# A change to a kernel

A Trainium2 kernel in raw Bass. Each change is traced through the code before it is run; then its result is given, and at the end why.

## The inputs

From the reference program:

~~~python
kernel_name = 'mk_cond_resid_d1_seqx_r4_f2d16c'
_drawn_inputs = setup_inputs
def setup_inputs(seed: int=0):
    np.random.seed(seed)
    _w = jnp.asarray
    def _rec_inputs():
        import jax
        import jax.numpy as jnp
        _rk = jax.random.key(seed)
        x = -0.000125 + 0.9999 * jax.random.normal(jax.random.fold_in(_rk, 1), (8, 512, 256), jnp.float32)
        _lenS = 512 - jax.random.randint(jax.random.fold_in(_rk, 7), (8,), 0, max(1, 512 // 4) + 1, jnp.int32)
        _lenS2 = 512 - jax.random.randint(jax.random.fold_in(_rk, 8), (8,), 0, max(1, 512 // 4) + 1, jnp.int32)
        cond_1024 = -0.00493535 + 1.00056 * jax.random.normal(jax.random.fold_in(_rk, 11), (8, 256), jnp.float32)
        return (x, cond_1024)
    x, cond_1024 = _rec_inputs()
    def _L0_cond_setup():
        import jax, jax.numpy as jnp
        import numpy as np
        INPUT_DIM = 256
        LATENT_DIM = 256
        key = jax.random.key(seed)
        ks = jax.random.split(key, 8)
        B, T = (64, 128)
        concat_dim = INPUT_DIM + LATENT_DIM
        s = lambda fan_in: 1.0 / np.sqrt(fan_in)
        return {'x': jax.random.normal(ks[0], (B, T, INPUT_DIM), dtype=jnp.float32), 'h0': jax.random.normal(ks[1], (B, LATENT_DIM), dtype=jnp.float32), 'w_W': jax.random.uniform(ks[2], (concat_dim, 2 * LATENT_DIM), jnp.float32, -s(concat_dim), s(concat_dim)), 'w_b': jax.random.uniform(ks[3], (2 * LATENT_DIM,), jnp.float32, -s(concat_dim), s(concat_dim)), 'wx_W': jax.random.uniform(ks[4], (INPUT_DIM, LATENT_DIM), jnp.float32, -s(INPUT_DIM), s(INPUT_DIM)), 'wx_b': jax.random.uniform(ks[5], (LATENT_DIM,), jnp.float32, -s(INPUT_DIM), s(INPUT_DIM)), 'wh_W': jax.random.uniform(ks[6], (LATENT_DIM, LATENT_DIM), jnp.float32, -s(LATENT_DIM), s(LATENT_DIM)), 'wh_b': jax.random.uniform(ks[7], (LATENT_DIM,), jnp.float32, -s(LATENT_DIM), s(LATENT_DIM))}
    _L0_cond_all = _L0_cond_setup()
    _L0_cond_in = {k: v for k, v in _L0_cond_all.items() if k in ('w_W', 'w_b', 'wx_W', 'wx_b', 'wh_W', 'wh_b')}
    del _L0_cond_all
    return {'x': x, 'cond_1024': cond_1024, 'L0_cond_w_W': _L0_cond_in['w_W'], 'L0_cond_w_b': _L0_cond_in['w_b'], 'L0_cond_wx_W': _L0_cond_in['wx_W'], 'L0_cond_wx_b': _L0_cond_in['wx_b'], 'L0_cond_wh_W': _L0_cond_in['wh_W'], 'L0_cond_wh_b': _L0_cond_in['wh_b']}
def setup_inputs(seed=0):
    import zlib
    import numpy as np
    out = dict(_drawn_inputs(seed))
    spreads = {}
    factors = {'L0_cond_w_b': 8.0, 'L0_cond_wh_b': 3.805}
    for name, (base, spread) in spreads.items():
        noise = np.random.default_rng([zlib.crc32(name.encode()), seed]).standard_normal(out[name].shape)
        drawn = base * np.exp(spread * noise) if base else spread * noise
        out[name] = jnp.asarray(drawn.astype(out[name].dtype))
    for name, factor in factors.items():
        out[name] = (out[name] * factor).astype(out[name].dtype)
    return out
~~~

## The kernel

This version passes the check below.

~~~python
import concourse.bass as bass
from concourse import mybir
from contextlib import ExitStack
def gated_recurrence(nc, x, h0, w_state, w_input, bias, out):
    fp32 = mybir.dt.float32
    bf16 = mybir.dt.bfloat16
    ALU = mybir.AluOpType
    ACT = mybir.ActivationFunctionType
    AX = mybir.AxisListType
    P = 128
    B = h0.shape[2]
    KC = h0.shape[1]
    G = KC * B
    T = x.shape[1] // G
    PARTS = 3
    GATES = w_state.shape[2] // (KC * P)
    R, Z, C = range(GATES)
    BIASES = GATES + 1
    HIDDEN, CANDIDATE = 2, 3
    SLOTS = PARTS + 1
    GROUP = 4
    BLOCK = 2 * GROUP
    NB = T // BLOCK
    ctx = ExitStack()
    with ctx:
        def sb(name, shape, dt):
            return ctx.enter_context(nc.sbuf_tensor(name, shape, dt))
        def pb(name):
            return ctx.enter_context(nc.psum_tensor(name, [P, 512], fp32))
        def sem(name):
            return ctx.enter_context(nc.semaphore(name))
        X = sb("X", [P, NB + 1, BLOCK * G], fp32)
        xsplit = sb("xsplit", [P, 2, PARTS, GROUP * G], fp32)
        wi32 = sb("wi32", [P, KC, GATES * KC * P], fp32)
        ws32 = sb("ws32", [P, KC, GATES * KC * P], fp32)
        wi = sb("wi", [P, PARTS, KC, GATES * KC * P], bf16)
        ws = sb("ws", [P, PARTS, KC, GATES * KC * P], bf16)
        bias32 = sb("bias32", [P, BIASES * KC * P], fp32)
        bparts = sb("bparts", [P, PARTS, BIASES * KC * P], bf16)
        brows = sb("brows", [P, BIASES * KC * P], bf16)
        ones = sb("ones", [P, GROUP * B], bf16)
        hist = sb("hist", [P, 2, PARTS, 2 * G], fp32)
        h0_sb = sb("h0_sb", [P, G], fp32)
        reset_row = sb("reset_row", [P, SLOTS * G], fp32)
        update_row = sb("update_row", [P, 2 * G], fp32)
        mix_row = sb("mix_row", [P, 2 * G], fp32)
        update = sb("update", [P, G], fp32)
        warm = sb("warm", [P, 1], fp32)
        bank_r = [pb(f"bank_r{i}") for i in range(2)]
        bank_z = [pb(f"bank_z{i}") for i in range(2)]
        bank_c = [pb(f"bank_c{i}") for i in range(2)]
        bank_rm = pb("bank_rm")
        reset_sum, memory = bank_rm[:, 0:G], bank_rm[:, 2 * G:(2 + SLOTS) * G]
        bank_zs = pb("bank_zs")
        update_sum = bank_zs[:, 0:G]
        wi_in, ws_in, small_in = sem("wi_in"), sem("ws_in"), sem("small_in")
        x_first_in, x_rest_in = sem("x_first_in"), sem("x_rest_in")
        warm_zeroed = sem("warm_zeroed")
        bias_zeroed = sem("bias_zeroed")
        rows_zeroed = sem("rows_zeroed")
        consts_ready = sem("consts_ready")
        bias_steps = sem("bias_steps")
        first_ready, rest_ready = sem("first_ready"), sem("rest_ready")
        second_ready, third_ready = sem("second_ready"), sem("third_ready")
        input_copied = sem("input_copied")
        input_mid = sem("input_mid")
        input_split = sem("input_split")
        state_ready = sem("state_ready")
        mid_ready = sem("mid_ready")
        low_ready = sem("low_ready")
        reset_summed = sem("reset_summed")
        update_summed = sem("update_summed")
        reset_reduced = sem("reset_reduced")
        update_reduced = sem("update_reduced")
        update_ready = sem("update_ready")
        memory_ready = sem("memory_ready")
        y_ready = sem("y_ready")
        memory_operands = sem("memory_operands")
        state_operands = sem("state_operands")
        y_out = sem("y_out")
        block = ctx.enter_context(nc.Block())
        def state(q, part=0):
            return hist[:, q, part, 1::2]
        def state_upper(q, part):
            return hist[:, q, part, :].bitcast(bf16)[:, 3::4]
        def upper(words):
            return words.bitcast(bf16)[:, 1::2]
        def part_sums(bank, s4):
            return bank[:, s4 * PARTS * G:(s4 + 1) * PARTS * G].rearrange("p (k c) -> p k c", k=PARTS)
        def memory_sums(par, s4):
            return bank_c[par][:, s4 * SLOTS * G:(s4 + 1) * SLOTS * G]
        @block.sync
        def _(sp):
            def load_x(a, b, loaded):
                sp.dma_start(X[:, a:b, :], x[:, a * BLOCK * G:b * BLOCK * G].rearrange(
                    "p (n c) -> p n c", c=BLOCK * G)).then_inc(loaded, 16)
            load_x(0, 1, x_first_in)
            sp.dma_start(wi32[:, :, :], w_input).then_inc(wi_in, 16)
            sp.dma_start(ws32[:, :, :], w_state).then_inc(ws_in, 16)
            load_x(1, NB // 2, x_rest_in)
            load_x(NB // 2, NB, x_rest_in)
            with sp.Fori(0, NB) as n:
                sp.wait_ge(y_ready, n * BLOCK + BLOCK)
                sp.dma_start(out[:, bass.ds(n * (BLOCK * G), BLOCK * G)],
                             X[:, bass.ds(n, 1), :].rearrange("p a c -> p (a c)")).then_inc(y_out, 16)
            sp.wait_ge(y_out, 16 * NB)
        @block.gpsimd
        def _(pool):
            nc.gpsimd.memset(warm[:, :], 0.0).then_inc(warm_zeroed, 1)
            nc.gpsimd.memset(bias32[:, :], 0.0).then_inc(bias_zeroed, 1)
            nc.gpsimd.memset(brows[:, :], 0.0).then_inc(rows_zeroed, 1)
            nc.gpsimd.memset(reset_row[:, :], 1.0).then_inc(rows_zeroed, 1)
            nc.gpsimd.memset(update_row[:, :], 0.0).then_inc(consts_ready, 1)
            nc.gpsimd.memset(ones[:, :], 1.0).then_inc(consts_ready, 1)
            nc.gpsimd.memset(X[:, NB, :], 0.0).then_inc(consts_ready, 1)
            pool.wait_ge(rows_zeroed, 2)
            nc.gpsimd.memset(reset_row[:, 0::SLOTS], 0.0).then_inc(consts_ready, 1)
            pool.wait_ge(small_in, 16 * (1 + PARTS))
            nc.gpsimd.tensor_copy(bparts[:, 0, :], bias32[:, :]).then_inc(bias_steps, 1)
            pool.wait_ge(bias_steps, 1)
            nc.gpsimd.tensor_tensor(bias32[:, :], bias32[:, :], bparts[:, 0, :], ALU.subtract).then_inc(bias_steps, 1)
            pool.wait_ge(bias_steps, 2)
            nc.gpsimd.tensor_copy(bparts[:, 1, :], bias32[:, :]).then_inc(bias_steps, 1)
            pool.wait_ge(bias_steps, 3)
            nc.gpsimd.tensor_tensor(bparts[:, 2, :], bias32[:, :], bparts[:, 1, :], ALU.subtract).then_inc(bias_steps, 1)
            pool.wait_ge(bias_steps, 4)
            for i in range(PARTS):
                nc.gpsimd.tensor_copy(brows[32 * i:32 * i + 1, :], bparts[32 * i:32 * i + 1, i, :]
                                      ).then_inc(consts_ready, 1)
            with pool.Fori(0, NB) as n:
                for s in range(BLOCK):
                    pool.wait_ge(low_ready, n * BLOCK + (s + 2))
                    y = X[:, bass.ds(n, 1), s * G:(s + 1) * G].rearrange("p a c -> p (a c)")
                    nc.gpsimd.tensor_tensor(y, y, state(1 - s % 2), ALU.add).then_inc(y_ready, 1)
        CONSTS = 4 + PARTS
        pieces = [(w32[:, kc, :], [w[:, i, kc, :] for i in range(PARTS)]) for w32, w in ((wi32, wi), (ws32, ws))
                  for kc in range(KC)]
        @block.scalar
        def _(act):
            act.dma_start(h0_sb[:, :], h0.rearrange("p k b -> p (k b)")).then_inc(small_in, 16)
            act.wait_ge(bias_zeroed, 1)
            for i in range(PARTS):
                act.dma_start(bias32[32 * i:32 * i + 1, :], bias).then_inc(small_in, 16)
            act.wait_ge(warm_zeroed, 1)
            nc.scalar.activation(warm[:, :], warm[:, :], ACT.Sigmoid)
            act.wait_ge(x_first_in, 16)
            for g in range(2):
                nc.scalar.activation(xsplit[:, g, 0, :], X[:, 0, g * GROUP * G:(g + 1) * GROUP * G],
                                     ACT.Copy).then_inc(input_copied, 1)
            for k in range(len(pieces) + 1):
                if k < len(pieces):
                    words, parts = pieces[k]
                    if k % KC == 0:
                        act.wait_ge(ws_in if k else wi_in, 16)
                    nc.scalar.activation(parts[0], words, ACT.Copy).then_inc(first_ready, 1)
                if k >= 1:
                    words, parts = pieces[k - 1]
                    act.wait_ge(rest_ready, k)
                    nc.scalar.activation(parts[1], words, ACT.Copy).then_inc(second_ready, 1)
            act.wait_ge(x_rest_in, 32)
            act.wait_ge(consts_ready, CONSTS)
            with act.Fori(0, NB) as n:
                for s in range(BLOCK):
                    q, par, s4 = s % 2, s // GROUP, s % GROUP
                    if s >= 1:
                        act.wait_ge(y_ready, n * BLOCK + s)
                    if s4 == 1:
                        nc.scalar.activation(
                            xsplit[:, par, 0, :],
                            X[:, bass.ds(n + 1, 1), par * GROUP * G:(par + 1) * GROUP * G].rearrange("p a c -> p (a c)"),
                            ACT.Copy)
                    act.wait_ge(reset_reduced, n * BLOCK + (s + 1))
                    nc.scalar.activation(reset_row[:, SLOTS - 1::SLOTS], reset_sum, ACT.Sigmoid
                                         ).then_inc(memory_operands, 1)
                    act.wait_ge(update_reduced, n * BLOCK + (s + 1))
                    nc.scalar.activation(update[:, :], update_sum, ACT.Sigmoid).then_inc(update_ready, 1)
                    nc.scalar.activation(update_row[:, 1::2], update_sum, ACT.Sigmoid, scale=-1.0)
                    act.wait_ge(memory_ready, n * BLOCK + (s + 1))
                    nc.scalar.activation(mix_row[:, 0::2], memory[:, SLOTS - 1::SLOTS], ACT.Tanh
                                         ).then_inc(state_operands, 1)
        @block.vector
        def _(dve):
            dve.wait_ge(small_in, 16 * (1 + PARTS))
            nc.vector.tensor_copy(state(0), h0_sb[:, :]).then_inc(state_ready, 1)
            dve.wait_ge(state_ready, 1)
            nc.vector.tensor_tensor(state(0, 1), state(0), state_upper(0, 0), ALU.subtract).then_inc(mid_ready, 1)
            dve.wait_ge(mid_ready, 1)
            nc.vector.tensor_tensor(state(0, 2), state(0, 1), state_upper(0, 1), ALU.subtract).then_inc(low_ready, 1)
            for g in range(2):
                dve.wait_ge(input_copied, g + 1)
                nc.vector.tensor_tensor(xsplit[:, g, 1, :], xsplit[:, g, 0, :], upper(xsplit[:, g, 0, :]),
                                        ALU.subtract).then_inc(input_mid, 1)
                dve.wait_ge(input_mid, g + 1)
                nc.vector.tensor_tensor(xsplit[:, g, 2, :], xsplit[:, g, 1, :], upper(xsplit[:, g, 1, :]),
                                        ALU.subtract).then_inc(input_split, 1)
            for k in range(len(pieces) + 1):
                if k < len(pieces):
                    words, parts = pieces[k]
                    dve.wait_ge(first_ready, k + 1)
                    nc.vector.tensor_tensor(words, words, parts[0], ALU.subtract).then_inc(rest_ready, 1)
                if k >= 1:
                    words, parts = pieces[k - 1]
                    dve.wait_ge(second_ready, k)
                    nc.vector.tensor_tensor(parts[2], words, parts[1], ALU.subtract).then_inc(third_ready, 1)
            with dve.Fori(0, NB) as n:
                for s in range(BLOCK):
                    q, par, s4, new = s % 2, s // GROUP, s % GROUP, 1 - s % 2
                    two_a_step = dve.snap(n * (2 * BLOCK) + 2 * (s + 1))
                    dve.wait_ge(reset_summed, n * BLOCK + (s + 1))
                    nc.vector.tensor_reduce(reset_sum, part_sums(bank_r[par], s4).rearrange("p k c -> p c k"),
                                            AX.X, ALU.add).then_inc(reset_reduced, 1)
                    dve.wait_ge(update_summed, n * BLOCK + (s + 1))
                    nc.vector.tensor_reduce(update_sum, part_sums(bank_z[par], s4).rearrange("p k c -> p c k"),
                                            AX.X, ALU.add).then_inc(update_reduced, 1)
                    dve.wait_ge(memory_operands, two_a_step)
                    nc.vector.tensor_tensor_scan(memory, reset_row[:, :], memory_sums(par, s4), 0.0,
                                                 ALU.mult, ALU.add).then_inc(memory_ready, 1)
                    dve.wait_ge(update_ready, n * BLOCK + (s + 1))
                    nc.vector.tensor_tensor(mix_row[:, 1::2], update[:, :], state(q), ALU.mult
                                            ).then_inc(state_operands, 1)
                    dve.wait_ge(state_operands, two_a_step)
                    nc.vector.tensor_tensor_scan(hist[:, new, 0, :], update_row[:, :], mix_row[:, :], 0.0,
                                                 ALU.mult, ALU.add).then_inc(state_ready, 1)
                    dve.wait_ge(state_ready, n * BLOCK + (s + 2))
                    nc.vector.tensor_tensor(state(new, 1), state(new), state_upper(new, 0),
                                            ALU.subtract).then_inc(mid_ready, 1)
                    dve.wait_ge(mid_ready, n * BLOCK + (s + 2))
                    nc.vector.tensor_tensor(state(new, 2), state(new, 1), state_upper(new, 1),
                                            ALU.subtract).then_inc(low_ready, 1)
                    if s4 == 1:
                        nc.vector.tensor_tensor(xsplit[:, par, 1, :], xsplit[:, par, 0, :],
                                                upper(xsplit[:, par, 0, :]), ALU.subtract)
                    if s4 == 2:
                        nc.vector.tensor_tensor(xsplit[:, par, 2, :], xsplit[:, par, 1, :],
                                                upper(xsplit[:, par, 1, :]), ALU.subtract)
        @block.tensor
        def _(pe):
            def weights(w, part, kc, gate, o):
                c = (gate * KC + o) * P
                return w[:, part, kc, c:c + P]
            def state_parts(q, n, kc):
                return hist[:, q, 0:n, :].bitcast(bf16)[:, :, 3 + 4 * B * kc:4 * B * (kc + 1):4]
            def input_part(g, part, kc):
                words = xsplit[:, g, part, :].rearrange("p (t k b) -> p t k b", k=KC, b=B)[:, :, kc, :]
                return words.bitcast(bf16)[:, :, 1::2]
            def step_sums(gate, par, s4, n, o):
                if gate == C:
                    return memory_sums(par, s4).rearrange("p (o b k) -> p o k b", o=KC, k=SLOTS)[:, o, 0:n, :]
                return part_sums((bank_r, bank_z)[gate][par], s4)[:, 0:n, o * B:(o + 1) * B]
            def group_sums(bias_of, par, o):
                if bias_of in (HIDDEN, CANDIDATE):
                    v = bank_c[par][:, 0:GROUP * SLOTS * G].rearrange("p (t o b k) -> p t o b k", o=KC, b=B, k=SLOTS)
                    return v[:, :, o, :, 0 if bias_of == HIDDEN else SLOTS - 1]
                v = (bank_r, bank_z)[bias_of][par][:, 0:GROUP * PARTS * G]
                return v.rearrange("p (t k c) -> p t k c", k=PARTS, c=G)[:, :, 0, o * B:(o + 1) * B]
            PAIRS = [(2, 0), (1, 1), (0, 2), (1, 0), (0, 1), (0, 0)]
            def input_products(par):
                for bias_of, gate in ((HIDDEN, None), (CANDIDATE, C), (R, R), (Z, Z)):
                    for o in range(KC):
                        c = (bias_of * KC + o) * P
                        yield (group_sums(bias_of, par, o), brows[:, c:c + P], ones[:, :],
                               o == 0 and bias_of != CANDIDATE)
                    if gate is None:
                        continue
                    for o in range(KC):
                        for kc in range(KC):
                            for i, j in PAIRS:
                                yield (group_sums(bias_of, par, o), weights(wi, i, kc, gate, o),
                                       input_part(par, j, kc), False)
            def issue(product):
                to, stationary, moving, first = product
                nc.tensor.matmul(to, stationary, moving, start=first, stop=True, skip_group_check=True)
            pe.wait_ge(third_ready, KC)
            pe.wait_ge(input_split, 2)
            pe.wait_ge(consts_ready, CONSTS)
            for product in input_products(0):
                issue(product)
            pe.wait_ge(third_ready, 2 * KC)
            with pe.Fori(0, NB) as n:
                for s in range(BLOCK):
                    q, par, s4 = s % 2, s // GROUP, s % GROUP
                    if s4 == 0:
                        ahead = list(input_products(1 - par))
                        each = len(ahead) // GROUP
                    def state_products(gate, i, n):
                        for o in range(KC):
                            for kc in range(KC):
                                last = nc.tensor.matmul(step_sums(gate, par, s4, n, o), weights(ws, i, kc, gate, o),
                                                        state_parts(q, n, kc), start=False, stop=True,
                                                        skip_group_check=True)
                        return last
                    pe.wait_ge(state_ready, n * BLOCK + (s + 1))
                    state_products(R, 2, 1)
                    state_products(Z, 2, 1)
                    pe.wait_ge(mid_ready, n * BLOCK + (s + 1))
                    state_products(R, 1, 2)
                    state_products(C, 2, 1)
                    pe.wait_ge(low_ready, n * BLOCK + (s + 1))
                    state_products(R, 0, 3).then_inc(reset_summed, 1)
                    state_products(Z, 1, 3)
                    state_products(Z, 0, 3).then_inc(update_summed, 1)
                    state_products(C, 1, 3)
                    state_products(C, 0, 3).then_inc(memory_operands, 1)
                    for product in ahead[s4 * each:(s4 + 1) * each]:
                        issue(product)
def kernel(x, cond_1024, L0_cond_w_W, L0_cond_w_b, L0_cond_wx_W, L0_cond_wx_b, L0_cond_wh_W, L0_cond_wh_b):
    import numpy as np
    import concourse.bacc as bacc
    from concourse.bass_utils import run_bass_kernel_spmd
    x, h0 = np.asarray(x), np.asarray(cond_1024)
    w_W, w_b = np.asarray(L0_cond_w_W), np.asarray(L0_cond_w_b)
    wx_W, wx_b = np.asarray(L0_cond_wx_W), np.asarray(L0_cond_wx_b)
    wh_W, wh_b = np.asarray(L0_cond_wh_W), np.asarray(L0_cond_wh_b)
    B, T, D = x.shape
    P = 128
    KC = D // P
    def rows(w):
        return np.ascontiguousarray(w.reshape(KC, P, -1).transpose(1, 0, 2))
    arrays = {
        "x": np.ascontiguousarray(x.reshape(B, T, KC, P).transpose(3, 1, 2, 0).reshape(P, T * KC * B)),
        "h0": np.ascontiguousarray(h0.reshape(B, KC, P).transpose(2, 1, 0)),
        "w_state": rows(np.concatenate([w_W[D:], wh_W], axis=1)),
        "w_input": rows(np.concatenate([w_W[:D], wx_W], axis=1)),
        "bias": np.ascontiguousarray(np.concatenate([w_b, wh_b, wx_b])[None, :]),
    }
    nc = bacc.Bacc("TRN2", target_bir_lowering=False, num_devices=1)
    args = [nc.dram_tensor(name, a.shape, mybir.dt.from_np(a.dtype), kind="ExternalInput").ap()
            for name, a in arrays.items()]
    out = nc.dram_tensor("y", arrays["x"].shape, mybir.dt.float32, kind="ExternalOutput").ap()
    gated_recurrence(nc, *args, out)
    r = run_bass_kernel_spmd(nc, [arrays], core_ids=[0])
    y = r.results[0]["y"]
    return np.ascontiguousarray(y.reshape(P, T, KC, B).transpose(3, 1, 2, 0).reshape(B, T, D))
~~~

## The check

Each version is built for the chip and then run in the instruction-level simulator with its race detector on. The run must end, and the outputs must be finite and agree with the reference within bounds. A version can fail by a data race, a semaphore race, a deadlock, NaN or inf, wrong values, a read of memory that it has not written, or a refusal by the build. The simulator fills memory that was never written with NaN and refuses most reads of bytes that still belong to an earlier tile. The race detector takes semaphore waits and drains, with what follows from them, as order. Queue order serves between TensorE's matmuls and transposes, except in the row-tile case below; on another engine it does not order a compute instruction's write after an earlier compute instruction's read, whatever the distance. It also counts as data races, when nothing orders them, two engines on one PSUM bank and 32-partition quadrant, reads included; two matmuls from different row tiles of one tiling mode into one bank and quadrant; and two Pool instructions in which different Q7 cores both read or both write the same 16 partitions, the cores being counted from each operand's start partition. A wait on an engine's compute instruction covers its earlier compute instructions. Most reads of SBUF or PSUM bytes last written under another tensor's name are refused, padding included.

## Change 1, to the kernel above

~~~diff
--- before.py
+++ after.py
@@ -35,10 +35,10 @@
         ws32 = sb("ws32", [P, KC, GATES * KC * P], fp32)
         wi = sb("wi", [P, PARTS, KC, GATES * KC * P], bf16)
         ws = sb("ws", [P, PARTS, KC, GATES * KC * P], bf16)
-        bias32 = sb("bias32", [P, BIASES * KC * P], fp32)
-        bparts = sb("bparts", [P, PARTS, BIASES * KC * P], bf16)
-        brows = sb("brows", [P, BIASES * KC * P], bf16)
-        ones = sb("ones", [P, GROUP * B], bf16)
+        bias32 = sb("bias32", [P, P], fp32)
+        bparts = sb("bparts", [P, PARTS, P], bf16)
+        brows = sb("brows", [P, P], bf16)
+        pick = sb("pick", [P, BIASES * KC, GROUP * B], bf16)
         hist = sb("hist", [P, 2, PARTS, 2 * G], fp32)
         h0_sb = sb("h0_sb", [P, G], fp32)
         reset_row = sb("reset_row", [P, SLOTS * G], fp32)
@@ -53,11 +53,11 @@
         reset_sum, memory = bank_rm[:, 0:G], bank_rm[:, 2 * G:(2 + SLOTS) * G]
         bank_zs = pb("bank_zs")
         update_sum = bank_zs[:, 0:G]
-        wi_in, ws_in, small_in = sem("wi_in"), sem("ws_in"), sem("small_in")
-        x_first_in, x_rest_in = sem("x_first_in"), sem("x_rest_in")
+        weights_in = [sem(f"weights_in{k}") for k in range(2 * KC)]
+        bias_in, h0_in, x_first_in = sem("bias_in"), sem("h0_in"), sem("x_first_in")
+        x_in = sem("x_in")
         warm_zeroed = sem("warm_zeroed")
-        bias_zeroed = sem("bias_zeroed")
-        rows_zeroed = sem("rows_zeroed")
+        zeroed = sem("zeroed")
         consts_ready = sem("consts_ready")
         bias_steps = sem("bias_steps")
         first_ready, rest_ready = sem("first_ready"), sem("rest_ready")
@@ -89,33 +89,47 @@
             return bank[:, s4 * PARTS * G:(s4 + 1) * PARTS * G].rearrange("p (k c) -> p k c", k=PARTS)
         def memory_sums(par, s4):
             return bank_c[par][:, s4 * SLOTS * G:(s4 + 1) * SLOTS * G]
+        pieces = [(w32[:, kc, :], [w[:, i, kc, :] for i in range(PARTS)], dram[:, kc, :])
+                  for w32, w, dram in ((wi32, wi, w_input), (ws32, ws, w_state)) for kc in range(KC)]
         @block.sync
         def _(sp):
-            def load_x(a, b, loaded):
-                sp.dma_start(X[:, a:b, :], x[:, a * BLOCK * G:b * BLOCK * G].rearrange(
-                    "p (n c) -> p n c", c=BLOCK * G)).then_inc(loaded, 16)
-            load_x(0, 1, x_first_in)
-            sp.dma_start(wi32[:, :, :], w_input).then_inc(wi_in, 16)
-            sp.dma_start(ws32[:, :, :], w_state).then_inc(ws_in, 16)
-            load_x(1, NB // 2, x_rest_in)
-            load_x(NB // 2, NB, x_rest_in)
-            with sp.Fori(0, NB) as n:
+            def load(to, n, loaded):
+                sp.dma_start(X[:, bass.ds(to, 1), :].rearrange("p a c -> p (a c)"),
+                             x[:, bass.ds(n * (BLOCK * G), BLOCK * G)]).then_inc(loaded, 16)
+            def store(n):
                 sp.wait_ge(y_ready, n * BLOCK + BLOCK)
                 sp.dma_start(out[:, bass.ds(n * (BLOCK * G), BLOCK * G)],
                              X[:, bass.ds(n, 1), :].rearrange("p a c -> p (a c)")).then_inc(y_out, 16)
+            for k, (words, parts, dram) in enumerate(pieces):
+                sp.dma_start(words, dram).then_inc(weights_in[k], 16)
+                if k == 0:
+                    load(0, 0, x_first_in)
+            load(1, 1, x_in)
+            with sp.Fori(0, NB - 2) as n:
+                sp.wait_ge(x_in, n * 16 + 16)
+                load(n + 2, n + 2, x_in)
+                store(n)
+            sp.wait_ge(x_in, (NB - 1) * 16)
+            load(NB, NB - 1, x_in)
+            store(NB - 2)
+            store(NB - 1)
             sp.wait_ge(y_out, 16 * NB)
+            sp.wait_ge(x_in, 16 * NB)
         @block.gpsimd
         def _(pool):
             nc.gpsimd.memset(warm[:, :], 0.0).then_inc(warm_zeroed, 1)
-            nc.gpsimd.memset(bias32[:, :], 0.0).then_inc(bias_zeroed, 1)
-            nc.gpsimd.memset(brows[:, :], 0.0).then_inc(rows_zeroed, 1)
-            nc.gpsimd.memset(reset_row[:, :], 1.0).then_inc(rows_zeroed, 1)
+            nc.gpsimd.memset(brows[:, :], 0.0).then_inc(zeroed, 1)
+            nc.gpsimd.memset(pick[:, :, :], 0.0).then_inc(zeroed, 1)
+            nc.gpsimd.memset(reset_row[:, :], 1.0).then_inc(zeroed, 1)
             nc.gpsimd.memset(update_row[:, :], 0.0).then_inc(consts_ready, 1)
-            nc.gpsimd.memset(ones[:, :], 1.0).then_inc(consts_ready, 1)
-            nc.gpsimd.memset(X[:, NB, :], 0.0).then_inc(consts_ready, 1)
-            pool.wait_ge(rows_zeroed, 2)
+            pool.wait_ge(zeroed, 3)
             nc.gpsimd.memset(reset_row[:, 0::SLOTS], 0.0).then_inc(consts_ready, 1)
-            pool.wait_ge(small_in, 16 * (1 + PARTS))
+            for i in range(PARTS):
+                v = pick[32 * i:32 * i + 32, :, :]
+                nc.gpsimd.affine_select(out=v, in_=v, compare_op=ALU.not_equal, fill=1.0, base=0,
+                                        pattern=[[-1, BIASES * KC], [0, GROUP * B]], channel_multiplier=1
+                                        ).then_inc(consts_ready, 1)
+            pool.wait_ge(bias_in, 16)
             nc.gpsimd.tensor_copy(bparts[:, 0, :], bias32[:, :]).then_inc(bias_steps, 1)
             pool.wait_ge(bias_steps, 1)
             nc.gpsimd.tensor_tensor(bias32[:, :], bias32[:, :], bparts[:, 0, :], ALU.subtract).then_inc(bias_steps, 1)
@@ -125,45 +139,42 @@
             nc.gpsimd.tensor_tensor(bparts[:, 2, :], bias32[:, :], bparts[:, 1, :], ALU.subtract).then_inc(bias_steps, 1)
             pool.wait_ge(bias_steps, 4)
             for i in range(PARTS):
-                nc.gpsimd.tensor_copy(brows[32 * i:32 * i + 1, :], bparts[32 * i:32 * i + 1, i, :]
-                                      ).then_inc(consts_ready, 1)
+                rows = slice(32 * i, 32 * i + 32)
+                nc.gpsimd.tensor_copy(brows[rows, :], bparts[rows, i, :]).then_inc(consts_ready, 1)
             with pool.Fori(0, NB) as n:
                 for s in range(BLOCK):
                     pool.wait_ge(low_ready, n * BLOCK + (s + 2))
                     y = X[:, bass.ds(n, 1), s * G:(s + 1) * G].rearrange("p a c -> p (a c)")
                     nc.gpsimd.tensor_tensor(y, y, state(1 - s % 2), ALU.add).then_inc(y_ready, 1)
-        CONSTS = 4 + PARTS
-        pieces = [(w32[:, kc, :], [w[:, i, kc, :] for i in range(PARTS)]) for w32, w in ((wi32, wi), (ws32, ws))
-                  for kc in range(KC)]
+        CONSTS = 2 + 2 * PARTS
         @block.scalar
         def _(act):
-            act.dma_start(h0_sb[:, :], h0.rearrange("p k b -> p (k b)")).then_inc(small_in, 16)
-            act.wait_ge(bias_zeroed, 1)
-            for i in range(PARTS):
-                act.dma_start(bias32[32 * i:32 * i + 1, :], bias).then_inc(small_in, 16)
+            act.dma_start(h0_sb[:, :], h0.rearrange("p k b -> p (k b)")).then_inc(h0_in, 16)
+            act.dma_start(bias32[:, :], bias).then_inc(bias_in, 16)
             act.wait_ge(warm_zeroed, 1)
             nc.scalar.activation(warm[:, :], warm[:, :], ACT.Sigmoid)
-            act.wait_ge(x_first_in, 16)
-            for g in range(2):
-                nc.scalar.activation(xsplit[:, g, 0, :], X[:, 0, g * GROUP * G:(g + 1) * GROUP * G],
-                                     ACT.Copy).then_inc(input_copied, 1)
             for k in range(len(pieces) + 1):
                 if k < len(pieces):
-                    words, parts = pieces[k]
-                    if k % KC == 0:
-                        act.wait_ge(ws_in if k else wi_in, 16)
+                    words, parts, _ = pieces[k]
+                    act.wait_ge(weights_in[k], 16)
                     nc.scalar.activation(parts[0], words, ACT.Copy).then_inc(first_ready, 1)
+                if k == 0:
+                    act.wait_ge(x_first_in, 16)
+                    for g in range(2):
+                        nc.scalar.activation(xsplit[:, g, 0, :], X[:, 0, g * GROUP * G:(g + 1) * GROUP * G],
+                                             ACT.Copy).then_inc(input_copied, 1)
                 if k >= 1:
-                    words, parts = pieces[k - 1]
+                    words, parts, _ = pieces[k - 1]
                     act.wait_ge(rest_ready, k)
                     nc.scalar.activation(parts[1], words, ACT.Copy).then_inc(second_ready, 1)
-            act.wait_ge(x_rest_in, 32)
             act.wait_ge(consts_ready, CONSTS)
             with act.Fori(0, NB) as n:
                 for s in range(BLOCK):
                     q, par, s4 = s % 2, s // GROUP, s % GROUP
                     if s >= 1:
                         act.wait_ge(y_ready, n * BLOCK + s)
+                    if s == 1:
+                        act.wait_ge(x_in, n * 16 + 16)
                     if s4 == 1:
                         nc.scalar.activation(
                             xsplit[:, par, 0, :],
@@ -180,26 +191,27 @@
                                          ).then_inc(state_operands, 1)
         @block.vector
         def _(dve):
-            dve.wait_ge(small_in, 16 * (1 + PARTS))
+            dve.wait_ge(h0_in, 16)
             nc.vector.tensor_copy(state(0), h0_sb[:, :]).then_inc(state_ready, 1)
             dve.wait_ge(state_ready, 1)
             nc.vector.tensor_tensor(state(0, 1), state(0), state_upper(0, 0), ALU.subtract).then_inc(mid_ready, 1)
             dve.wait_ge(mid_ready, 1)
             nc.vector.tensor_tensor(state(0, 2), state(0, 1), state_upper(0, 1), ALU.subtract).then_inc(low_ready, 1)
-            for g in range(2):
-                dve.wait_ge(input_copied, g + 1)
-                nc.vector.tensor_tensor(xsplit[:, g, 1, :], xsplit[:, g, 0, :], upper(xsplit[:, g, 0, :]),
-                                        ALU.subtract).then_inc(input_mid, 1)
-                dve.wait_ge(input_mid, g + 1)
-                nc.vector.tensor_tensor(xsplit[:, g, 2, :], xsplit[:, g, 1, :], upper(xsplit[:, g, 1, :]),
-                                        ALU.subtract).then_inc(input_split, 1)
             for k in range(len(pieces) + 1):
                 if k < len(pieces):
-                    words, parts = pieces[k]
+                    words, parts, _ = pieces[k]
                     dve.wait_ge(first_ready, k + 1)
                     nc.vector.tensor_tensor(words, words, parts[0], ALU.subtract).then_inc(rest_ready, 1)
+                if k == 0:
+                    for g in range(2):
+                        dve.wait_ge(input_copied, g + 1)
+                        nc.vector.tensor_tensor(xsplit[:, g, 1, :], xsplit[:, g, 0, :], upper(xsplit[:, g, 0, :]),
+                                                ALU.subtract).then_inc(input_mid, 1)
+                        dve.wait_ge(input_mid, g + 1)
+                        nc.vector.tensor_tensor(xsplit[:, g, 2, :], xsplit[:, g, 1, :], upper(xsplit[:, g, 1, :]),
+                                                ALU.subtract).then_inc(input_split, 1)
                 if k >= 1:
-                    words, parts = pieces[k - 1]
+                    words, parts, _ = pieces[k - 1]
                     dve.wait_ge(second_ready, k)
                     nc.vector.tensor_tensor(parts[2], words, parts[1], ALU.subtract).then_inc(third_ready, 1)
             with dve.Fori(0, NB) as n:
@@ -257,8 +269,7 @@
             def input_products(par):
                 for bias_of, gate in ((HIDDEN, None), (CANDIDATE, C), (R, R), (Z, Z)):
                     for o in range(KC):
-                        c = (bias_of * KC + o) * P
-                        yield (group_sums(bias_of, par, o), brows[:, c:c + P], ones[:, :],
+                        yield (group_sums(bias_of, par, o), brows[:, :], pick[:, bias_of * KC + o, :],
                                o == 0 and bias_of != CANDIDATE)
                     if gate is None:
                         continue
@@ -321,7 +332,8 @@
         "h0": np.ascontiguousarray(h0.reshape(B, KC, P).transpose(2, 1, 0)),
         "w_state": rows(np.concatenate([w_W[D:], wh_W], axis=1)),
         "w_input": rows(np.concatenate([w_W[:D], wx_W], axis=1)),
-        "bias": np.ascontiguousarray(np.concatenate([w_b, wh_b, wx_b])[None, :]),
+        "bias": np.concatenate([np.pad(b.reshape(-1, P), ((0, 32 - b.size // P), (0, 0)))
+                                for b in 3 * [np.concatenate([w_b, wh_b, wx_b])]] + [np.zeros((32, P), w_b.dtype)]),
     }
     nc = bacc.Bacc("TRN2", target_bir_lowering=False, num_devices=1)
     args = [nc.dram_tensor(name, a.shape, mybir.dt.from_np(a.dtype), kind="ExternalInput").ap()
~~~

### Trace

1. Hunks in order.
- Shapes: `bias32` [128,128] fp32, `bparts` [128,3,128], `brows` [128,128]; `ones` is replaced by `pick` [128,8,32] bf16.
- Semaphores: `weights_in[0..3]`, `bias_in`, `h0_in`, `x_in`, `zeroed` replace `wi_in`, `ws_in`, `small_in`, `x_rest_in`, `bias_zeroed`, `rows_zeroed`.
- Sync: weights load in four pieces; X loads one block at a time inside the store loop; `X[:, NB]` is filled by DMA.
- Pool: memsets of `bias32` and `X[:, NB, :]` go; `pick` is zeroed, then three `affine_select`; `brows` copies take 32 rows.
- `CONSTS = 2 + 2 * PARTS`.
- Scalar: one bias DMA, per-piece waits, x copies moved under `k == 0`, wait on `x_in` at `s == 1`.
- Vector: waits `h0_in`; x splits moved under `k == 0`.
- Tensor: bias product is `brows[:, :]` against `pick[:, bias_of * KC + o, :]`.
- Host: bias becomes a padded [128,128] array.

2. Sizes. B=8, KC=2, G=16, T=512, GATES=3, BIASES=4, BLOCK=8, NB=64. A block of X is 128 fp32 per partition. SBUF use shrinks: the three bias tensors drop from 1024 columns to 128, and `pick` adds 512 bytes.

3. Host bias. The concatenation has 512+256+256 = 1024 values, reshaped to (8,128), padded to 32 rows. Three copies plus 32 zero rows give [128,128], the shape of `bias32`. Row 32i+j holds chunk j, and j = `bias_of * KC + o` matches the old offset `c` divided by P: w_b gives chunks 0-3 (R, Z), wh_b 4-5 (HIDDEN), wx_b 6-7 (CANDIDATE). Is `bias32` read unwritten now its memset is gone? The DMA writes all 128 partitions, and Pool reads after `pool.wait_ge(bias_in, 16)`, which has one producer.

4. Bias product. `out[m,n] = sum_k brows[k,m] * pick[k,j,n]`. It needs `pick[32i+j, j, :] = 1` for i=0..2 and zero elsewhere. The select computes partition times 1 minus j, keeps the input (0) where this is not equal to zero, and fills 1.0 where it is zero. With the channel counted from the slice's start, local row j gets the ones, which is the needed pattern. With an absolute partition index, only i=0 would get ones, and the mid and low bias parts would vanish, leaving a bf16 bias. The Trainium skill does not say which index `affine_select` uses; the DVE page counts channels from the instruction's start partition for its own state, which concerns another engine. Rows 96-127 of `brows` and `pick` hold the memset zeros, so nothing unwritten reaches the array. Moving size is 32 columns, equal to the 4×8 output. Both operands span 128 partitions in bf16.

5. Pool ordering. `zeroed` counts `brows`, `pick`, `reset_row`: 3, and `pool.wait_ge(zeroed, 3)` precedes the strided memset, the selects and the `brows` copies. Do two Pool instructions put different cores on the same 16 partitions? The selects run on 0-31, 32-63, 64-95 with no waits between them; they are disjoint from each other. Neighbours before them: the `update_row` memset and the `reset_row[:, 0::SLOTS]` memset, both over 128 partitions, neither covered by `zeroed` 3. Counted from the start partition, the select at 32-63 uses cores 0-1, while the memsets write partitions 32-63 with cores 2-3. These are different tensors, but the check's wording names partitions only.

6. That suspicion is tested against the later waits. The old code had an unordered pair of the same kind only if the `brows[32:33]` or the `brows[64:65]` copy lacked a wait, and neither did: `bias_steps` 4 covered all earlier Pool work. After those old copies the loop waits `low_ready` ≥ 2, which follows PE's `consts_ready` wait. So the old code gives no evidence either way. In the new code the memset of `reset_row[:, 0::SLOTS]` (cores 2-3 writing partitions 32-63) and the select with i=1 (cores 0-1 writing partitions 32-63) have no wait between them: the line order is `wait_ge(zeroed, 3)`, memset, selects. The same holds for i=2 with cores 4-5 against 0-1. Both write.

7. After the selects. `pool.wait_ge(bias_in, 16)` waits on a DMA and does not cover them. The next instruction, `tensor_copy(bparts[:, 0, :], bias32[:, :])`, reads and writes all 128 partitions with cores 2-3 on 32-63, while the select i=1 reads and writes 32-63 with cores 0-1. Again no Pool semaphore lies between: the first is `bias_steps` 1, after the copy. By the printed rule, different cores both read and both write the same 16 partitions. The Trainium skill, GPSIMD Engine Reference, states that consecutive Pool instructions are no barrier between cores. If the rule also demands overlapping bytes, these pairs are clean, since `pick`, `reset_row` and `bparts` are distinct. The rule lists "both read" as a race, which shared bytes alone would not make a hazard; this points to a partition-level rule.

8. `brows` copies. They follow `bias_steps` 4 and are mutually disjoint in partitions; each has input and output on the same start. Closed by that wait.

9. `consts_ready`: `update_row` 1, strided memset 1, selects 3, copies 3 = 8 = `CONSTS`. Waiters take only the full value.

10. `x_in`. Block 1 brings 16. Trip n waits 16(n+1), then loads block n+2: n=0 waits 16, n=30 waits 496, n=61 waits 992 and loads block 63, giving 1008. Then the wait for 63·16 = 1008, and `load(NB, NB - 1)` gives 1024. One load is in flight at a time, so each value has one meaning for SP. ACT waits 16(n+1) at s=1 before reading block n+1. Is the next increment ordered with ACT's wait? Load n+2 is issued after SP has seen 16(n+1), so the value cannot be reached by a mix; n=63 waits 1024 and reads `X[:, 64]`, written by the last load from x block 63. The s=5 read follows the same wait.

11. Deadlock? Load n+2 follows `store(n-1)`, which needs `y_ready` 8n, the end of block n-1. ACT needs block n+2 in trip n+1. No cycle. Pool's add on block n follows `low_ready`, which descends from ACT's wait in trip n-1; ACT's copies of block n precede it through `state_operands`.

12. Prologue. `weights_in[k]` each has one DMA. ACT order: part0(0), x copies, part0(1), wait `rest_ready` 1, part1(0). DVE: state, subtract(0), x splits, subtract(1), third(0). Every wait names an earlier-issued producer. PE's waits `third_ready` 2, `input_split` 2 are unchanged.

13. Weighing. Counts, DMA order and written bytes close. Two open points: the selects at start partitions 32 and 64 sit beside full-width Pool instructions with no Pool wait, which meets the printed partition rule in the prologue on every schedule; and the channel index of `affine_select`, which could give wrong values later. The race would come first. It rests on reading the rule by partition rather than by byte, so a pass remains quite possible; the forecast leans to a data race.

Verdict before the run: it fails with a data race (chance of passing: 42 in 100).

### Result

The version failed with a data race.

~~~text
RaceCondition: Serialization hazard (Pool instruction with Q7 core 2 writing SBUF partitions 32-47 then Pool instruction with Q7 core 0 writing SBUF partitions 32-47): the earlier instruction is Pool instruction #10 and engine Pool is only synchronized with Pool instructions through #8 when the current instruction issues; two Q7 cores both reading, or both writing, the same 16 SBUF partitions at the same time can corrupt data and hang the Pool engine (seen on trn2 hardware). Make the Pool engine wait for the earlier instruction's completion before it issues the current one.
Earlier instruction:
I-107 :  PL Memset wait:S[zeroed]>=3 out=[dt.float32@reset_row_set:[[64, 128], [4, 16]]] mode=Const constant=0  update:S[consts_ready]++1
Current instruction:
I-111 :  PL TensorScalarAffineSelect out=[dt.bfloat16@pick_set+8192:[[256, 32], [1, 256]]] in=[R[Pool_val_1065353216_112], dt.bfloat16@pick_set+8192:[[256, 32], [1, 256]]] base=0 pattern=[[-1, 8], [0, 32]] channel_multiplier=1 compare_op=AluOpType.not_equal fill_value=nan  update:S[consts_ready]++1
~~~

## Trying a fix

Step 6 found this pair: the message's #10 is the `reset_row[:, 0::SLOTS]` memset, core 2 on partitions 32-47; I-111, at `pick_set+8192`, is the `i=1` select, core 0 there. Step 7's pair, selects then `bparts` copy, needs a wait too. `consts_ready` 2 and 5 cover both.

~~~diff
--- before.py
+++ after.py
@@ -125,4 +125,5 @@
             pool.wait_ge(zeroed, 3)
             nc.gpsimd.memset(reset_row[:, 0::SLOTS], 0.0).then_inc(consts_ready, 1)
+            pool.wait_ge(consts_ready, 2)
             for i in range(PARTS):
                 v = pick[32 * i:32 * i + 32, :, :]
@@ -130,4 +131,5 @@
                                         pattern=[[-1, BIASES * KC], [0, GROUP * B]], channel_multiplier=1
                                         ).then_inc(consts_ready, 1)
+            pool.wait_ge(consts_ready, 2 + PARTS)
             pool.wait_ge(bias_in, 16)
             nc.gpsimd.tensor_copy(bparts[:, 0, :], bias32[:, :]).then_inc(bias_steps, 1)
~~~

Before the selects `consts_ready` has two producers, both memsets; before the `bparts` copy it has five, with the three selects. Each wait needs them all, and later increments are issued after it, so neither a deadlock nor a semaphore race follows. The selects touch disjoint partitions. `CONSTS` stays 8, and the `brows` copies precede the loop's `low_ready` wait through PE. The remaining risk is the channel index of `affine_select`: an absolute one would give wrong bias parts. Chance of passing: 84 in 100.

The patched version passed the check.

The pass confirms that waits at `consts_ready` 2 and 5 order the Pool work as the check asks; the patched version was not run on a chip. The patch cures the fault and keeps the whole change. The `i=0` select waits too, though its cores match the memsets' there. The second wait was not tested alone, and the pass does not prove it necessary. No other place needs mending.

## Why change 1 failed

The rule is the check's own: two Pool instructions in which different Q7 cores both read or both write the same 16 partitions race when nothing orders them, whatever tensors they touch. Before the change the Pool instructions on offset slices were the `brows` copies, and `pool.wait_ge(bias_steps, 4)` covered all Pool work in front of them. The message reports corruption and hangs seen on trn2.

The trace in hindsight. Step 6 decided it, and it holds: it named the pair that the run stopped at. The result settles the doubt of steps 7 and 13: the rule goes by partition, since `reset_row` and `pick` share no bytes. Step 7's second pair, selects against the `bparts` copy, was not run alone; the patched version orders it with `consts_ready` 5. Step 4 left the channel index open; the patched version keeps the selects unchanged and its outputs stay within the bounds in the simulator, which settles nothing about the chip.

To carry over. When a change adds a Pool instruction or removes a wait between two, list the pairs of Pool instructions that start at different partitions and both read or both write some of the same partitions through different cores, whatever tensors they touch. Look between the two for a drain, or for a wait on the completion of the earlier one, of a Pool compute instruction after it, or of work that itself waited for one of these; a wait on a DMA that did not wait for the earlier Pool instruction does not serve.
